# A change to a kernel

A Trainium2 kernel in Tile. Each change is traced through the code before it is run; then its result is given, and at the end why.

## The inputs

From the reference program:

~~~python
kernel_name = 'mk_prb_d1_jaxref_r2_1632b0'
~~~

The reference program's inputs, by name, type and shape:

~~~text
L0_attn_x: float32 [8, 1024, 512]
L0_attn_wq: float32 [512, 16, 32]
L0_attn_wk: float32 [512, 16, 32]
L0_attn_wv: float32 [512, 16, 32]
L0_attn_wo: float32 [512, 512]
L0_attn_omega: float32 [128, 32]
L0_attn_ln1_g: float32 [512]
L0_attn_ln1_b: float32 [512]
L0_attn_w1: float32 [512, 2048]
L0_attn_b1: float32 [2048]
L0_attn_w2: float32 [2048, 512]
L0_attn_b2: float32 [512]
L0_attn_ln2_g: float32 [512]
L0_attn_ln2_b: float32 [512]
L0_ffn_W_r: float32 [512, 512]
L0_ffn_W_k: float32 [512, 512]
L0_ffn_W_v: float32 [512, 512]
L0_ffn_mu_r: float32 [512]
L0_ffn_mu_k: float32 [512]
~~~

## The kernel

This version passes the check below.

~~~python
import heapq
import math
from contextlib import ExitStack
from itertools import islice
import concourse.bass as bass
import concourse.tile as tile
from concourse import mybir
from concourse._compat import with_exitstack
F32 = mybir.dt.float32
F16 = mybir.dt.float16
I32 = mybir.dt.int32
AF = mybir.ActivationFunctionType
ALU = mybir.AluOpType
AX = mybir.AxisListType
PSUM = bass.MemoryType.PSUM
DRAM = bass.MemoryType.DRAM
NB, S, D = 8, 1024, 512
H, HK, M = 16, 32, 128
FF = 2048
NG = 4
BLK = 512
XO = 16
NBK = NB * S // BLK
SX = 4.0
SW = 256.0
SV = 4.0
SU = 16.0
SG = 16.0
SKA = 4.0
KSC = 32.0 ** -0.25
EPSP = 0.375
LNA = math.log(EPSP / (1e-6 * 128.0 ** 0.5))
ZSUM = 2.0 ** 8
BF16 = mybir.dt.bfloat16
QLO = ['p', 'v', 'p', 'v']
BF16 = mybir.dt.bfloat16
NU = NB * 8
KPOOL = {"v", "skk", "e2", "ekh", "ekl", "kvp0", "kvp1", "kvp2", "kvp3", "kvb0", "kvb1", "kvb2", "kvb3",
         "xt", "nbL", "mvL", "mxk", "bik", "nsqk", "kvr", "kvz", "eps"}
CPOOL = {"xb", "mx4", "xs", "df", "xm", "kr", "rsg"}
QPOOL = {"xq", "skq", "eq", "pq", "nm", "rc", "ot", "oT", "mxq", "biq", "nsqq", "zq", "epq", "w1s"}
U2_BUFS = 6
WPOOL = {"v": 4, "q": 1}
LASTF = 10
CM0 = 7
TK = 72.55
TQ = 72.6
TC = 78.8
TM = 81.6
QT = (0.68, 0.77, 0.86, 0.95)
QDT = (0.27, 0.49)
QDF = (0.45, 0.75)
QF = (0.10, 0.30, 0.52, 0.90)
@with_exitstack
def block_kernel(ctx, tc, x, wq, wk, wv, wo, om3, ln1_g, ln1_b, w1, b1, w2, b2,
                 ln2_g, ln2_b, wr, wkk, wvv, mu_r, mu_k, out):
    nc = tc.nc
    dram = ctx.enter_context(tc.tile_pool(name="dram", bufs=1, space=DRAM))
    xn_d = [dram.tile([128, D], F32, name=f"xnd{i}") for i in range(NB * 8)]
    xt_d = [dram.tile([128, 2, 4, BLK], F16, name=f"xtd{i}") for i in range(NBK)]
    w1_d = [dram.tile([128, 2, 4, 128], F16, name=f"w1d{i}") for i in range(16)]
    w2_d = [dram.tile([128, 2, 512], F16, name=f"w2d{i}") for i in range(16)]
    z_d = [dram.tile([128, NG, 2, 4, 33], F16, name=f"zd{i}") for i in range(NB)]
    ep_d = [dram.tile([128, NG, 4, 33], F32, name=f"epd{i}") for i in range(NB)]
    ff_d = [dram.tile([128, D], F32, name=f"ffd{i}") for i in range(NB * 8)]
    pmm = ctx.enter_context(tc.tile_pool(name="pmm", bufs=2, space=PSUM))
    mem = {"n": 0}
    def mmt(shape, name):
        mem["n"] += 1
        if "px" in mem and mem["n"] % 3 == 0:
            return mem["px"].tile(shape, F32, name=name, tag="mm")
        return pmm.tile(shape, F32, name=name, tag="mm")
    wp = ctx.enter_context(tc.tile_pool(name="wA", bufs=1))
    sp = ctx.enter_context(tc.tile_pool(name="spA", bufs=2))
    low = ExitStack()
    early = ExitStack()
    proj = ExitStack()
    last = ExitStack()
    qctx = ExitStack()
    mctx = ExitStack()
    pools = {}
    P = {}
    pin = {"pe": None}
    def open_k():
        pools["wk"] = early.enter_context(tc.tile_pool(name="wK", bufs=1, side="right"))
        pools["k"] = early.enter_context(tc.tile_pool(name="spK", bufs=2, side="right"))
    def open_c():
        pools["wc"] = low.enter_context(tc.tile_pool(name="wC", bufs=1))
        pools["c"] = low.enter_context(tc.tile_pool(name="spC", bufs=2))
    def open_q():
        early.close()
        pools["wq"] = qctx.enter_context(tc.tile_pool(name="wQ", bufs=1, side="right"))
        pools["q"] = qctx.enter_context(tc.tile_pool(name="spQ", bufs=2, side="right"))
    def open_m():
        low.close()
        pools["wm"] = mctx.enter_context(tc.tile_pool(name="wM", bufs=1))
        pools["m"] = mctx.enter_context(tc.tile_pool(name="spM", bufs=2))
    def open_p():
        mem["px"] = proj.enter_context(tc.tile_pool(name="pmx", bufs=1, space=PSUM))
        pac = proj.enter_context(tc.tile_pool(name="pac", bufs=1, space=PSUM))
        ppj = proj.enter_context(tc.tile_pool(name="ppj", bufs=2, space=PSUM, side="right"))
        P["pj"] = (ppj, "pj", [128, 2, 4, 128])
        P["ac"] = (pac, "ac", [128, 512])
        mem["ac"] = pst("kac", "ac")
    def after(ins, name):
        tc.add_manual_dep(
            ins, name, mybir.DependencyInfo(mybir.DependencyClass.NoSync, mybir.DependencyReason.DATA),
            reason="issue order",
        )
    def chained(key, r):
        if key in pin:
            if pin[key]:
                after(r.ins, pin[key])
            pin[key] = r.ins.name
        return r
    def mm(*a, **k):
        return chained("pe", nc.tensor.matmul(*a, **k))
    def mm3(ps, stat, mov, sel_s, sel_m):
        n = 0
        for c in range(4):
            for a, w in ((0, 0), (0, 1), (1, 0)):
                mm(ps, sel_s(stat[a], c), sel_m(mov[w], c), start=(n == 0), stop=(n == 11))
                n += 1
    def tail_banks():
        pin["ex"] = None
        proj.close()
        del mem["px"]
        pS = last.enter_context(tc.tile_pool(name="pS", bufs=2, space=PSUM, reuse_waits="tile"))
        P["pj"] = (pS, "pS", [128, 1, 4, 128])
        P["ac"] = (pS, "pS", [128, 512])
        mem["acc"] = mctx.enter_context(
            tc.tile_pool(name="pacc", bufs=4, space=PSUM, side="right", reuse_waits="tile")
        )
    def end_banks():
        last.close()
        mem["pw"] = mctx.enter_context(tc.tile_pool(name="pw", bufs=2, space=PSUM, reuse_waits="tile"))
    def st(shape, dt, name, bufs=2, tag=None):
        tag = tag or name
        pool = pools["k"] if tag in KPOOL else pools["c"] if tag in CPOOL else pools["q"] if tag in QPOOL else sp
        return pool.tile(shape, dt, name=name, tag=tag, bufs=bufs)
    def sm_(shape, dt, name, bufs=2, tag=None):
        return pools["m"].tile(shape, dt, name=name, tag=tag or name, bufs=bufs)
    def pst(name, k):
        pool, tag, shape = P[k]
        return pool.tile(shape, F32, name=name, tag=tag)
    def pac_t(name, n, pat=None, at=None, **kw):
        t = pst(name, "ac")[:, 0:n] if at is None else mem["ac"][:, at:at + n]
        return t.rearrange(pat, **kw) if pat else t
    class Pinned:
        def __init__(self, eng, key):
            self.eng, self.key = eng, key
            pin[key] = None
        def __getattr__(self, nm):
            f = getattr(self.eng, nm)
            return lambda *a, **k: chained(self.key, f(*a, **k))
    dve, act, gps, spq = (
        Pinned(nc.vector, "dve"), Pinned(nc.scalar, "act"), Pinned(nc.gpsimd, "gps"), Pinned(nc.sync, "spq")
    )
    def us(t):
        return t / 15.4
    def stats(pool, t, mv, tag, bufs=2):
        bst = pool.tile([128, 6], F32, name="bst" + tag, tag="bst" + tag, bufs=bufs)
        dve.bn_stats(bst, t)
        dve.bn_aggr(mv, bst)
    def rsqrt(pool, mv, eps, tag, scale=1.0, bufs=2):
        n = mv.shape[1]
        def sm(nm):
            return pool.tile([128, n], F32, name=nm + tag, tag=nm + tag, bufs=bufs)
        v = sm("va")
        dve.tensor_scalar(v, mv[:, :, 1], eps, None, ALU.add)
        y = sm("rs")
        yi = y.bitcast(I32)
        dve.tensor_scalar(yi, v.bitcast(I32), 1, None, ALU.logical_shift_right)
        dve.tensor_scalar(yi, yi, -1, 0x5F3759DF, ALU.mult, ALU.add)
        w = sm("nw")
        dve.tensor_tensor(w, v, y, ALU.mult)
        dve.tensor_tensor(w, w, y, ALU.mult)
        dve.scalar_tensor_tensor(w, w, -10.0 / 3.0, w, ALU.add, ALU.mult)
        dve.scalar_tensor_tensor(y, w, 5.0, y, ALU.add, ALU.mult)
        kap = -3.0 * scale / 16.0
        dve.scalar_tensor_tensor(w, v, kap * 9.0 / 64.0, y, ALU.mult, ALU.mult)
        dve.tensor_tensor(w, w, y, ALU.mult)
        dve.scalar_tensor_tensor(y, w, -3.0 * kap, y, ALU.add, ALU.mult)
        return y
    def ln_stats(pool, ts, eps, tag, scale=1.0, bufs=2):
        n = len(ts)
        mv = pool.tile([128, n, 2], F32, name="mv" + tag, tag="mv" + tag, bufs=bufs)
        for i, t in enumerate(ts):
            stats(pool, t, mv[:, i, :], tag, bufs)
        y = rsqrt(pool, mv, eps, tag, scale, bufs)
        return [(mv[:, i, 0:1], y[:, i:i + 1]) for i in range(n)]
    ones16 = wp.tile([128, 128], F16)
    gps.memset(ones16, 1.0)
    zmean = wp.tile([128, 128], BF16)
    gps.memset(zmean, 1.0 / ZSUM)
    epsc = wp.tile([128, 1], F32)
    gps.memset(epsc, EPSP)
    oms = wp.tile([96, 128], F16)
    mur = wp.tile([128, 4], F32)
    muk = wp.tile([128, 4], F32)
    def consts():
        o3 = sp.tile([96, 128], F32, tag="e", bufs=4, name="o3")
        spq.dma_start(out=o3, in_=om3)
        omf = sp.tile([96, 128], F16, tag="e", bufs=4, name="omf")
        act.activation(omf, o3, AF.Copy, scale=SU)
        oml = sp.tile([96, 128], F16, tag="e", bufs=4, name="oml")
        dve.scalar_tensor_tensor(oml, o3, SU, omf, ALU.mult, ALU.subtract)
        dve.tensor_copy(oms[0:64, :], omf[0:64, :])
        dve.tensor_copy(oms[64:96, :], oml[64:96, :])
        spq.dma_start(out=mur, in_=mu_r)
        spq.dma_start(out=muk, in_=mu_k)
    W = {}
    WSRC = {"v": wv, "k": wk, "q": wq, "fk": wkk, "fr": wr, "fv": wvv, "o": wo}
    def load_w(nm):
        pool = pools["wk"] if nm in "vk" else wp if nm == "q" else pools["wq"] if nm == "o" else pools["wc"]
        wh = pool.tile([128, 4, 512], F16, name="wh" + nm)
        wl = pool.tile([128, 4, 512], F16, name="wl" + nm)
        W[nm] = (wh, wl)
        n = 4 if nm == "v" else 2
        for c0 in range(0, 4, n):
            sts = []
            for c in range(c0, c0 + n):
                t = sp.tile([128, 512], F32, name="wst", tag="e", bufs=4)
                spq.dma_start(out=t, in_=WSRC[nm][c * 128:(c + 1) * 128, :])
                sts.append(t)
            yield 0.35
            for c, t in zip(range(c0, c0 + n), sts):
                act.activation(wh[:, c, :], t, AF.Copy, scale=SW)
                if nm in WPOOL and c < WPOOL[nm]:
                    act.activation(t, t, AF.Copy, scale=SW)
                    gps.tensor_tensor(wl[:, c, :], t, wh[:, c, :], ALU.subtract)
                else:
                    dve.scalar_tensor_tensor(wl[:, c, :], t, SW, wh[:, c, :], ALU.mult, ALU.subtract)
                yield 0.1
    xblk = {}
    xbt = {}
    xst = {}
    xts = {}
    xmv = {}
    vt = {}
    stk = {}
    kst = {}
    nrm = {}
    qst = {}
    kvp = {}
    kvz = {}
    ots = {}
    zq = {}
    xq = {}
    def Lx(i):
        xt = xts[i] = st([128, D], F32, "xt", 6)
        spq.dma_start(out=xt, in_=x[i * 128:(i + 1) * 128, :])
    def Ls(i):
        n, k = divmod(i, 4)
        if k == 0:
            xmv[n] = st([128, 4, 2], F32, "mvL", 2)
        stats(pools["k"], xts[i], xmv[n][:, k, :], "L")
    def Lr(n):
        mv = xmv[n]
        y = rsqrt(pools["k"], mv, 1e-5, "L", SX)
        nb = st([128, 4], F32, "nbL", 2)
        dve.scalar_tensor_tensor(nb, mv[:, :, 0], -1.0, y, ALU.mult, ALU.mult)
        xst[n] = (nb, y)
    def Ln(b, j):
        blk = j // 4
        i = b * 8 + j
        if j % 4 == 0:
            xb = st([128, 2, 4, XO + BLK], F16, "xb", 3)
            if blk == 0:
                gps.memset(xb[:, :, :, XO - 1:XO], 0.0)
            else:
                gps.tensor_copy(
                    xb[:, :, :, XO - 1:XO], xbt[b, blk - 1][:, :, :, XO + BLK - 1:XO + BLK]
                )
            xbt[b, blk] = xb
            xblk[b, blk] = (xb[:, 0], xb[:, 1])
        xb = xbt[b, blk]
        tt = slice((j % 4) * 128 + XO, (j % 4) * 128 + XO + 128)
        xt = xts.pop(i)
        nb, rs = xst[i // 4]
        act.activation(xt, xt, AF.Identity, bias=nb[:, i % 4:i % 4 + 1], scale=rs[:, i % 4:i % 4 + 1])
        yield us(0.65)
        hl = st([128, 2, D], F16, "u2", U2_BUFS)
        act.copy(hl[:, 0, :], xt)
        yield us(0.75)
        gps.tensor_tensor(hl[:, 1, :], xt, hl[:, 0, :], ALU.subtract)
        yield us(2.6)
        spq.dma_start(
            out=xb[:, :, :, tt], in_=hl.rearrange("p z (c k) -> p (z c) k", c=4), transpose=True
        )
        spq.dma_start(out=xn_d[i], in_=xt)
    def xstore(b, blk):
        spq.dma_start(out=xt_d[b * 2 + blk], in_=xbt[b, blk][:, :, :, XO:XO + BLK])
    def V(b, j):
        xp = xblk[b, j // 4]
        tt = slice((j % 4) * 128 + XO, (j % 4) * 128 + XO + 128)
        ps = mmt([128, 512], "psv")
        mm3(ps, xp, W["v"], lambda t, c: t[:, c, tt], lambda t, c: t[:, c, :])
        p3 = ps.rearrange("p (h k) -> p h k", h=H)
        sc = SV / (SX * SW)
        yield us(2.7)
        v = st([128, H, 65], F16, "v", 7)
        vt[b, j] = v
        gps.memset(v[:, :, 32:33], 1.0)
        act.activation(v[:, :, 0:32], p3, AF.Copy, scale=sc)
        yield us(1.5)
        dve.scalar_tensor_tensor(v[:, :, 33:65], p3, sc, v[:, :, 0:32], ALU.mult, ALU.subtract)
    def proj_a(kind, b, u):
        blk, g = divmod(u, NG)
        ps = mmt([128, 512], "psu")
        gs = slice(g * 128, (g + 1) * 128)
        if kind == "k":
            mov, tsl = xblk[b, blk], slice(XO, XO + BLK)
        else:
            if g == 0:
                xq[b, blk] = st([128, 2, 4, BLK], F16, "xq", 1)
                spq.dma_start(out=xq[b, blk], in_=xt_d[b * 2 + blk])
            t = xq[b, blk]
            mov, tsl = (t[:, 0], t[:, 1]), slice(0, BLK)
        mm3(ps, W[kind], mov, lambda t, c: t[:, c, gs], lambda t, c: t[:, c, tsl])
        sc = KSC * SU / (SX * SW)
        if kind == "k":
            yield us(2.65)
        u2 = st([128, 2, BLK], F16, "u2", U2_BUFS)
        act.activation(u2[:, 0, :], ps, AF.Copy, scale=sc)
        if kind == "k":
            yield us(1.2)
        dve.scalar_tensor_tensor(u2[:, 1, :], ps, sc, u2[:, 0, :], ALU.mult, ALU.subtract)
        if kind == "k":
            yield us(1.2)
        ud = dram.tile([128, 2, BLK], F16, name="ud", tag="ud" + kind, bufs=8)
        spq.dma_start(out=ud, in_=u2)
        stk[kind, b, u] = ud
        uT = st([128, 2, 4, 128], F16, "u2", U2_BUFS)
        spq.dma_start(out=uT, in_=u2.rearrange("p z (t k) -> p (z t) k", t=4), transpose=True)
        nrm[kind, b, u] = uT
    def norm(kind, b, u):
        uT = nrm[kind, b, u]
        uu = st([128, 4, 4, 32], F32, "e", 4)
        gps.tensor_tensor(uu.rearrange("p t h k -> p t (h k)"), uT[:, 0], uT[:, 1], ALU.add)
        uu = uu.rearrange("p t h k -> p (t h) k")
        if kind == "k":
            yield us(4.0)
        act.activation(uu, uu, AF.Square, scale=1.0 / SU)
        if kind == "k":
            yield us(6.0)
        sq = st([128, 16], F32, "sq")
        dve.tensor_reduce(sq, uu, AX.X, ALU.add)
        nsq = st([128, 16], F32, "nsq" + kind, 3)
        dve.tensor_scalar(nsq, sq, -0.5, LNA, ALU.mult, ALU.add)
        nrm[kind, b, u] = nsq
    def proj_l(kind, b, u):
        ud = stk[kind, b, u]
        sk = st([96, 4, BLK], F16, "sk" + kind, 2)
        for r, z in ((0, 0), (32, 1), (64, 0)):
            spq.dma_start(
                out=sk[r:r + 32, :, :], in_=ud[:, z, :].rearrange("(j k) t -> k j t", j=4)
            )
        stk[kind, b, u] = sk
    def exps(kind, b, u, t0, nt, e):
        sk, nsq = stk[kind, b, u], nrm[kind, b, u]
        pj = pst("pj", "pj")
        for w in range(nt):
            for h in range(4):
                mm(
                    pj[:, w, h, :], sk[:, h, (t0 + w) * 128:(t0 + w + 1) * 128], oms, start=True, stop=True
                )
        n = nt * 4
        mx = st([128, n], F32, "mx" + kind, 4)
        dve.tensor_reduce(mx, pj[:, 0:nt].rearrange("p w h m -> p (w h) m"), AX.X, ALU.max)
        bi = st([128, n], F32, "bi" + kind, 4)
        dve.scalar_tensor_tensor(
            bi, mx, -1.0 / (SU * SU), nsq[:, t0 * 4:t0 * 4 + n], ALU.mult, ALU.add
        )
        for w in range(nt):
            for h in range(4):
                chained("ex", act.activation(
                    e[:, w, h, :], pj[:, w, h, :], AF.Exp, bias=bi[:, w * 4 + h:w * 4 + h + 1],
                    scale=1.0 / (SU * SU),
                ))
    def KB(b, u, p):
        sk, nsq = stk["k", b, u], nrm["k", b, u]
        e = st([128, 2, 4, 128], F32, "e2", 2)
        pj = pst("pj", "pj")
        for w in range(2):
            for h in range(4):
                mm(
                    pj[:, w, h, :], sk[:, h, (p * 2 + w) * 128:(p * 2 + w + 1) * 128], oms, start=True, stop=True
                )
        yield us(1.0)
        mx = st([128, 8], F32, "mxk", 4)
        dve.tensor_reduce(mx, pj.rearrange("p w h m -> p (w h) m"), AX.X, ALU.max)
        yield us(1.3)
        bi = st([128, 8], F32, "bik", 4)
        dve.scalar_tensor_tensor(bi, mx, -1.0 / (SU * SU), nsq[:, p * 8:p * 8 + 8], ALU.mult, ALU.add)
        yield us(1.5 if p == 0 else 4.4)
        for w in range(2):
            for h in range(4):
                act.activation(
                    e[:, w, h, :], pj[:, w, h, :], AF.Exp, bias=bi[:, w * 4 + h:w * 4 + h + 1],
                    scale=1.0 / (SU * SU),
                )
            yield us(1.45)
        eh = st([128, 2, 4, 128], F16, "ekh", 3)
        el = st([128, 2, 4, 128], F16, "ekl", 3)
        act.activation(eh, e, AF.Identity, bias=epsc)
        yield us(5.5)
        dve.scalar_tensor_tensor(el, e, EPSP, eh, ALU.add, ALU.subtract)
        kst[b, u, p] = (eh, el)
    def KC(b, u):
        blk, g = divmod(u, NG)
        ac = pac_t("ackv", 260, "p (h k) -> p h k", at=0, h=4)
        for t in range(4):
            eh, el = kst[b, u, t // 2]
            v = vt[b, blk * 4 + t]
            for h in range(4):
                hh = g * 4 + h
                mm(
                    ac[:, h, :], eh[:, t % 2, h, :], v[:, hh, :], start=(t == 0 and h == 0), stop=False,
                    skip_group_check=True,
                )
                mm(
                    ac[:, h, 0:33], el[:, t % 2, h, :], v[:, hh, 0:33], start=False,
                    stop=(t == 3 and h == 3), skip_group_check=True,
                )
        yield us(2.5)
        if blk == 0:
            kp = st([128, 4, 65], F32, f"kvp{g}", 1)
            dve.tensor_copy(kp, ac)
            kvp[b, g] = kp
        else:
            kt = kvp[b, g]
            dve.tensor_tensor(kt, kt, ac, ALU.add)
        if blk:
            zb = st([128, 4], BF16, f"kvb{g}", 1)
            dve.tensor_copy(zb, kt[:, :, 32:33].rearrange("p h o -> p (h o)"))
            yield us(0.9)
            gps.tensor_tensor(kt[:, :, 0:32], kt[:, :, 0:32], kt[:, :, 33:65], ALU.add)
            kvz[b, g] = (kt, zb)
    def KD(b, g):
        kt, zb = kvz[b, g]
        sm = pac_t("acs", 4, at=500)
        mm(sm, zmean, zb, start=True, stop=True)
        yield us(8.6)
        rz = st([128, 4], F32, "kvr", 2)
        dve.reciprocal(rz, sm)
        kn = kt[:, :, 0:33]
        dve.tensor_tensor(kn, kn, rz[:, :, None].to_broadcast([128, 4, 33]), ALU.mult)
        z = st([128, 2, 4, 33], F16, "kvz", 2)
        dve.tensor_copy(z[:, 0], kn)
        dve.tensor_tensor(z[:, 1], kn, z[:, 0], ALU.subtract)
        kvz[b, g] = z
    def KE(b, g):
        z = kvz[b, g]
        sm = pac_t("acs", 132, "p (h k) -> p h k", at=320, h=4)
        mm(sm, ones16, z[:, 0], start=True, stop=False)
        mm(sm, ones16, z[:, 1], start=False, stop=True)
        yield us(1.3)
        ep = st([128, 4, 33], F32, "eps", 2)
        act.activation(ep, sm, AF.Copy, scale=EPSP)
        yield us(2.5)
        spq.dma_start(out=z_d[b][:, g], in_=z)
        spq.dma_start(out=ep_d[b][:, g], in_=ep)
    mixd = {}
    kact = {}
    rr = {}
    def mix(bk, p):
        b, blk = divmod(bk, 2)
        hh, ll = xblk[b, blk]
        if p == 0:
            mixd[bk] = {nm: st([128, 2, 4, BLK], F16, "mx4", 4) for nm in "kr"}
        xm = {nm: st([128, 2, BLK], F32, "xm", 2) for nm in "kr"}
        o = XO - 1
        for w in range(2):
            c = p * 2 + w
            xs = st([128, BLK + 1], F32, "xs", 1)
            gps.tensor_tensor(xs, hh[:, c, o:o + BLK + 1], ll[:, c, o:o + BLK + 1], ALU.add)
            yield us(1.5)
            df = st([128, BLK], F32, "df", 1)
            gps.tensor_tensor(df, xs[:, 1:BLK + 1], xs[:, 0:BLK], ALU.subtract)
            yield us(4.0)
            for nm, mu in (("k", muk), ("r", mur)):
                dve.scalar_tensor_tensor(
                    xm[nm][:, w], df, mu[:, c:c + 1], xs[:, 0:BLK], ALU.mult, ALU.add
                )
                yield us(1.2)
        yield us(1.2)
        cs = slice(p * 2, p * 2 + 2)
        for nm in "kr":
            m = mixd[bk][nm]
            act.copy(m[:, 0, cs, :], xm[nm])
            yield us(3.2)
            dve.tensor_tensor(m[:, 1, cs, :], xm[nm], m[:, 0, cs, :], ALU.subtract)
            yield us(0.4)
    def ffn_k(bk, d):
        if d == 0:
            kact[bk] = st([128, 2, 4, BLK], F16, "kx4", 4, "mx4")
        k4 = kact[bk]
        m = mixd[bk]["k"]
        ps = mmt([128, BLK], "psk")
        ds = slice(d * 128, (d + 1) * 128)
        mm3(ps, W["fk"], (m[:, 0], m[:, 1]), lambda t, c: t[:, c, ds], lambda t, c: t[:, c, :])
        yield us(3.2)
        kr = st([128, BLK], F32, "kr", 2)
        act.activation(kr, ps, AF.Relu, scale=SKA ** 0.5 / (SX * SW))
        yield us(0.8)
        act.activation(kr, kr, AF.Square)
        yield us(0.8)
        act.copy(k4[:, 0, d, :], kr)
        yield us(0.8)
        gps.tensor_tensor(k4[:, 1, d, :], kr, k4[:, 0, d, :], ALU.subtract)
    def ffn_r(bk, t):
        m = mixd[bk]["r"]
        ps = mmt([128, 512], "psr")
        tt = slice(t * 128, (t + 1) * 128)
        mm3(ps, (m[:, 0], m[:, 1]), W["fr"], lambda a, c: a[:, c, tt], lambda a, c: a[:, c, :])
        yield us(3.2)
        r = st([128, 512], F32, "rsg", 2)
        act.activation(r, ps, AF.Tanh, scale=0.5 / (SX * SW))
        rr[bk, t] = r
    def ffn_o(bk, t):
        k4 = kact[bk]
        ps = mmt([128, 512], "psf")
        tt = slice(t * 128, (t + 1) * 128)
        mm3(ps, (k4[:, 0], k4[:, 1]), W["fv"], lambda a, c: a[:, c, tt], lambda a, c: a[:, c, :])
        yield us(3.2)
        r = rr[bk, t]
        dve.scalar_tensor_tensor(r, r, 1.0, ps, ALU.add, ALU.mult)
        yield us(4.2)
        spq.dma_start(out=ff_d[bk * 4 + t], in_=r)
    def QB(b, u, t):
        if t == 0:
            qst[b, u] = []
        if u == 0 and t == 0:
            z = st([128, NG, 2, 4, 33], F16, "zq", 2)
            spq.dma_start(out=z, in_=z_d[b])
            ep = st([128, NG, 4, 33], F32, "epq", 2)
            spq.dma_start(out=ep, in_=ep_d[b])
            zq[b] = (z, ep)
        e = st([128, 1, 4, 128], F32, "e", 4)
        exps("q", b, u, t, 1, e)
        e = e[:, 0]
        eq = st([128, 2, 4, 128], F16, "eq", 3)
        act.copy(eq[:, 0], e)
        eng = nc.vector if QLO[t] == "v" else nc.gpsimd
        eng.tensor_tensor(eq[:, 1], e, eq[:, 0], ALU.subtract)
        pq = st([128, 2, 4, 128], F16, "pq", 4)
        spq.dma_start(out=pq, in_=eq.rearrange("p z h m -> p (z h) m"), transpose=True)
        qst[b, u].append(pq)
    def QD(b, u, p):
        blk, g = divmod(u, NG)
        zt, et = zq[b]
        z, ep = zt[:, g], et[:, g]
        if p == 0:
            ots[b, u] = st([128, 4, 128], F32, "ot", 2)
        ot = ots[b, u]
        ac = pac_t("acn", 264, "p (w h k) -> p w h k", w=2, h=4)
        for w in range(2):
            pq = qst[b, u][p * 2 + w]
            for h in range(4):
                for a, c in ((0, 0), (0, 1), (1, 0)):
                    mm(
                        ac[:, w, h, :], pq[:, a, h, :], z[:, c, h, :], start=(a + c == 0), stop=(a == 1),
                        skip_group_check=True,
                    )
        nm = st([128, 2, 4, 33], F32, "nm", 2)
        dve.tensor_tensor(
            nm.rearrange("p w h k -> p w (h k)"),
            ac.rearrange("p w h k -> p w (h k)"),
            ep.rearrange("p h k -> p (h k)")[:, None, :].to_broadcast([128, 2, 132]),
            ALU.add,
        )
        rc = st([128, 8], F32, "rc", 3)
        dve.reciprocal(rc, nm[:, :, :, 32:33].rearrange("p w h o -> p (w h o)"))
        dve.tensor_tensor(
            ot[:, p * 2:p * 2 + 2, :].rearrange("p w (h k) -> p (w h) k", h=4),
            nm[:, :, :, 0:32].rearrange("p w h k -> p (w h) k"),
            rc[:, :, None].to_broadcast([128, 8, 32]),
            ALU.mult,
        )
    def QE(b, u):
        ot = ots[b, u]
        o2 = st([128, 2, 4, 128], F16, "u2", U2_BUFS)
        act.copy(o2[:, 0], ot)
        gps.tensor_tensor(o2[:, 1], ot, o2[:, 0], ALU.subtract)
        oT = st([128, 2, 4, 128], F16, "oT", 6)
        spq.dma_start(out=oT, in_=o2.rearrange("p z t k -> p (z t) k"), transpose=True)
        ots[b, u] = (oT[:, 0], oT[:, 1])
    x1T = {}
    x1s = {}
    gel = {}
    accs = {}
    w1t = {}
    cst = {}
    w2t = {}
    def bvec(src, name):
        t = pools["wm"].tile([128, D], F32, name=name, tag=name, bufs=1)
        spq.dma_start(out=t, in_=src[None, :].to_broadcast([128, D]))
        cst[name] = t
    def mlp_consts():
        bvec(ln1_g, "g1")
        bvec(ln1_b, "be1")
        b1t = cst["b1"] = pools["wm"].tile([128, 16], F32, name="b1t")
        spq.dma_start(out=b1t, in_=b1)
        bvec(b2, "bb2")
        w2t[0] = pools["wm"].tile([128, 16, 512], F16, name="w2h")
        w2t[1] = pools["wm"].tile([128, 16, 512], F16, name="w2l")
    def split_mlp(k):
        fc = k // 2
        stg = st([128, 512], F32, "e", 4)
        if k % 2 == 0:
            src = w1[:, fc * 128:(fc + 1) * 128].rearrange("(c p) k -> p c k", p=128)
            dst = w1_d[fc].rearrange("p z c k -> p z (c k)")
            spq.dma_start(out=stg.rearrange("p (c k) -> p c k", c=4), in_=src)
        else:
            dst = w2_d[fc]
            spq.dma_start(out=stg, in_=w2[fc * 128:(fc + 1) * 128, :])
        yield us(4.5)
        hl = st([128, 2, 512], F16, "u2", U2_BUFS)
        act.activation(hl[:, 0], stg, AF.Copy, scale=SW)
        yield us(0.8)
        act.activation(stg, stg, AF.Copy, scale=SW)
        yield us(0.8)
        gps.tensor_tensor(hl[:, 1], stg, hl[:, 0], ALU.subtract)
        yield us(4.0)
        spq.dma_start(out=dst, in_=hl)
    def get_w1(n, fc):
        t = w1t[n, fc] = st([128, 2, 4, 128], F16, "w1s", 4)
        spq.dma_start(out=t, in_=w1_d[fc])
    def load_w2(fc):
        for z in range(2):
            spq.dma_start(out=w2t[z][:, fc, :], in_=w2_d[fc][:, z])
    XSC = SV * SW
    def O(n, t):
        b, blk = divmod(n, 2)
        i = n * 4 + t
        xn = sm_([128, D], F32, "xn", 2)
        spq.dma_start(out=xn, in_=xn_d[i])
        ps = mmt([128, 512], "pso")
        o4 = [[ots[b, blk * 4 + c][z] for c in range(4)] for z in range(2)]
        mm3(ps, o4, W["o"], lambda a, c: a[c][:, t, :], lambda t, c: t[:, c, :])
        x1 = sm_([128, D], F32, "x1", 10)
        dve.scalar_tensor_tensor(x1, xn, XSC / SX, ps, ALU.mult, ALU.add)
        x1s.setdefault(n, []).append(x1)
    def stats1(n):
        x1s[n] = list(zip(x1s[n], ln_stats(pools["m"], x1s[n], 1e-6 * XSC * XSC, "P", bufs=2)))
    def pre(n, t):
        if t == 0:
            x1T[n] = sm_([128, 2, 4, BLK], F16, "x1b", 2)
        tt = slice(t * 128, (t + 1) * 128)
        x1, (mean, rs) = x1s[n][t]
        dve.scalar_tensor_tensor(x1, x1, mean, cst["g1"], ALU.subtract, ALU.mult)
        dve.scalar_tensor_tensor(x1, x1, rs, cst["be1"], ALU.mult, ALU.add)
        hl = st([128, 2, D], F16, "u2", U2_BUFS)
        act.activation(hl[:, 0, :], x1, AF.Copy, scale=SX)
        dve.scalar_tensor_tensor(hl[:, 1, :], x1, SX, hl[:, 0, :], ALU.mult, ALU.subtract)
        spq.dma_start(
            out=x1T[n][:, :, :, tt], in_=hl.rearrange("p z (c k) -> p (z c) k", c=4), transpose=True
        )
        gps.tensor_tensor(x1, x1, cst["bb2"], ALU.add)
    def mlp1(n, fc):
        if "pw" in mem and fc % 2:
            ps = mem["pw"].tile([128, BLK], F32, name="psw1", tag="w1")
        else:
            ps = mmt([128, BLK], "psw0")
        w, xt = w1t[n, fc], x1T[n]
        mm3(ps, (w[:, 0], w[:, 1]), (xt[:, 0], xt[:, 1]), lambda a, c: a[:, c, :], lambda a, c: a[:, c, :])
        g = sm_([128, BLK], F32, "g", 2)
        chained("ex", act.activation(
            g, ps, AF.Gelu, scale=1.0 / (SX * SW), bias=cst["b1"][:, fc:fc + 1]
        ))
        if n == NBK - 1 and fc >= LASTF:
            gg = st([128, 2, BLK], F16, "gg", 6, "oT")
        else:
            gg = sm_([128, 2, BLK], F16, "gg", 5)
        dve.tensor_scalar(gg[:, 0], g, SG, None, ALU.mult)
        dve.scalar_tensor_tensor(gg[:, 1], g, SG, gg[:, 0], ALU.mult, ALU.subtract)
        gel[n, fc] = gg
    def mlp2(n, fc, ts=range(4)):
        gg = gel[n, fc]
        for t in ts:
            if fc == 0:
                accs[n, t] = mem["acc"].tile([128, 512], F32, name="acc", tag="acc")
            a = accs[n, t]
            tt = slice(t * 128, (t + 1) * 128)
            mm(a, gg[:, 0, tt], w2t[0][:, fc, :], start=(fc == 0), stop=False)
            mm(a, gg[:, 0, tt], w2t[1][:, fc, :], start=False, stop=False)
            mm(a, gg[:, 1, tt], w2t[0][:, fc, :], start=False, stop=(fc == 15))
    fins = {}
    def fin_a(n, tt=range(4)):
        for t in tt:
            y = x1s[n][t][0]
            dve.scalar_tensor_tensor(y, accs[n, t], 1.0 / (SG * SW), y, ALU.mult, ALU.add)
            fins[n, t] = y
    def fin_s(n, tt=range(4)):
        if n == 0:
            bvec(ln2_g, "g2")
            bvec(ln2_b, "be2")
        ys = [fins[n, t] for t in tt]
        for t, y, ms in zip(tt, ys, ln_stats(pools["m"], ys, 1e-6, "F", bufs=2)):
            fins[n, t] = (y, *ms)
    def fin_b(n, t):
        y, mean, rs = fins[n, t]
        i = n * 4 + t
        f = sm_([128, 512], F32, "xf", 3)
        spq.dma_start(out=f, in_=ff_d[i])
        xi = sm_([128, 512], F32, "xf", 3)
        spq.dma_start(out=xi, in_=x[i * 128:(i + 1) * 128, :])
        gps.tensor_tensor(xi, xi, cst["be2"], ALU.add)
        dve.scalar_tensor_tensor(xi, f, 0.5 / (SKA * SW), xi, ALU.mult, ALU.add)
        dve.scalar_tensor_tensor(y, y, mean, cst["g2"], ALU.subtract, ALU.mult)
        dve.scalar_tensor_tensor(y, y, rs, xi, ALU.mult, ALU.add)
        spq.dma_start(out=out[i * 128:(i + 1) * 128, :], in_=y)
    ev = []
    def at(tau, f, *a):
        ev.append((tau, len(ev), f, a))
    def unpin():
        for key in ("act", "dve", "gps", "spq"):
            pin.pop(key, None)
    open_k()
    open_c()
    open_p()
    at(-8.0, load_w, "v")
    at(-3.2, load_w, "k")
    at(-3.6, consts)
    for nm, tau in (("fk", 1.6), ("fr", 3.2), ("fv", 4.8)):
        at(tau, load_w, nm)
    for i in range(NU):
        b, u = divmod(i, 8)
        at(i - 5 + us(0.5) if i > 5 else -9, Lx, i)
        at(i - 4 + us(4.9) if i > 3 else -7, Ls, i)
        if u % 4 == 0:
            at(i - 1 + us(7.3) if i else -6, Lr, i // 4)
        at(i + us(3.3) if i > 3 else -5 + 0.1 * i, Ln, b, u)
        if u % 4 == 3:
            at(i + 1.5, xstore, b, u // 4)
        at(i + 3 + us(9.45), V, b, u)
        at(i + 4 + us(2.56), proj_a, "k", b, u)
        at(i + 4 + us(10.6), proj_l, "k", b, u)
        at(i + 4 + us(12.6), norm, "k", b, u)
        at(i + 5 + us(9.0), KB, b, u, 0)
        at(i + 5 + us(14.56), KB, b, u, 1)
        at(i + 7 + us(7.7), KC, b, u)
        if u >= 4:
            at(i + 8 + us(2.53), KD, b, u - 4)
            at(i + 9 + us(7.65 if b < NB - 1 else 0.0), KE, b, u - 4)
    GR = [("k", 0), ("k", 1), ("k", 2), ("k", 3), ("r", 0), ("r", 1), ("o", 0), ("o", 1), ("r", 2),
          ("r", 3), ("o", 2), ("o", 3)]
    spots = [c + us(o) for c in range(CM0, CM0 + 71) for o in (0.0, 5.12, 12.0)]
    spots = [t for k, t in enumerate(spots) if k % 10 != 9]
    for bk in range(NBK):
        for k, (nm, a) in enumerate(GR):
            tau = spots[bk * 12 + k]
            if k == 0:
                for p in range(2):
                    at(tau - 2.9 + 1.3 * p, mix, bk, p)
            at(tau, {"k": ffn_k, "r": ffn_r, "o": ffn_o}[nm], bk, a)
    for k in range(32):
        at(12.3 + 1.5 * k, split_mlp, k)
    at(TK, unpin)
    at(TK, open_q)
    at(TQ - 4.95, load_w, "q")
    at(TQ + 2.05, load_w, "o")
    for i in range(NU):
        b, u = divmod(i, 8)
        s = TQ + i
        e = 0.45 if 0 < i < TM - TQ else 0
        at(s + 0.31 - e, proj_a, "q", b, u)
        at(s + 0.32 - e, proj_l, "q", b, u)
        at(s + 0.96 - e, norm, "q", b, u)
        for t in range(4):
            at(s + 1 + (QT if s + 1 >= TM else QF)[t], QB, b, u, t)
        for p in range(2):
            at(s + 2 + (QDT if s + 2 >= TM else QDF)[p], QD, b, u, p)
        at(s + 2.60 + (0.2 if s + 2 < TM else 0), QE, b, u)
    at(TC, open_m)
    at(TC, mlp_consts)
    at(TM - 0.05, tail_banks)
    at(TM + 4 * NBK - 5.0, end_banks)
    for n in range(NBK):
        for t in range(4):
            at(TQ + 4 * n + 6 + (t // 2 if n else 0.3 * (t // 2)) + 0.50 + 0.01 * (t % 2), O, n, t)
            at(TQ + 4 * n + (8.1 if n else 7.3) + 0.15 * t, pre, n, t)
        at(TQ + 4 * n + (7.9 if n else 7.2), stats1, n)
        for fc in range(16):
            s = TM + 4 * n + fc // 4
            tau = s + (0.0, 0.09, 0.40, 0.58)[fc % 4]
            if n == 0:
                at(tau - 1.0 if fc > 3 else TM - 5.0 + fc, get_w1, n, fc)
                at(tau - 0.8, load_w2, fc)
            else:
                at(tau - 0.4, get_w1, n, fc)
            at(tau, mlp1, n, fc)
            if n == NBK - 1 and fc >= LASTF:
                continue
            k = fc % 4
            if k == 0:
                at(s + 0.78, mlp2, n, fc)
            elif k == 1:
                at(s + 0.87, mlp2, n, fc)
            else:
                at(s + 1 + (0.18, 0.70)[k - 2], mlp2, n, fc)
        if n < NBK - 1:
            at(TM + 4 * n + 4.705, fin_a, n)
            at(TM + 4 * n + 5.10, fin_s, n)
            for t in range(4):
                at(TM + 4 * n + 5.2 + 0.2 * t, fin_b, n, t)
        else:
            for t in range(4):
                for fc in range(LASTF, 16):
                    at(TM + 4 * n + 4.0 + 0.1 * t, mlp2, n, fc, (t,))
                at(TM + 4 * n + 4.0 + 0.1 * t, fin_a, n, (t,))
                at(TM + 4 * n + 4.0 + 0.1 * t, fin_s, n, (t,))
                at(TM + 4 * n + 4.0 + 0.1 * t, fin_b, n, t)
    todo = [(tau, k, f, a) for tau, k, f, a in ev]
    heapq.heapify(todo)
    seq = len(ev)
    while todo:
        tau, k, f, a = heapq.heappop(todo)
        g = f(*a) if callable(f) else f
        if g is not None:
            d = next(g, None)
            if d is not None:
                heapq.heappush(todo, (tau + d, seq, g, ()))
                seq += 1
    last.close()
    mctx.close()
    qctx.close()
_INS = [
    "x", "wq", "wk", "wv", "wo", "om3", "ln1_g", "ln1_b", "w1", "b1", "w2", "b2",
    "ln2_g", "ln2_b", "wr", "wkk", "wvv", "mu_r", "mu_k",
]
def kernel(**inputs):
    import numpy as np
    import concourse.bacc as bacc
    from concourse.bass_utils import run_bass_kernel_spmd
    a = {k: np.asarray(v) for k, v in inputs.items()}
    A = lambda n: a["L0_attn_" + n]
    Fn = lambda n: a["L0_ffn_" + n]
    data = {
        "x": A("x").reshape(NB * S, D),
        "wq": A("wq").reshape(D, D),
        "wk": A("wk").reshape(D, D),
        "wv": A("wv").reshape(D, D),
        "wo": A("wo"),
        "om3": np.concatenate([A("omega").T] * 3, axis=0),
        "ln1_g": A("ln1_g"),
        "ln1_b": A("ln1_b"),
        "w1": A("w1"),
        "b1": A("b1").reshape(16, 128).T,
        "w2": A("w2"),
        "b2": A("b2"),
        "ln2_g": A("ln2_g"),
        "ln2_b": A("ln2_b"),
        "wr": Fn("W_r").T,
        "wkk": Fn("W_k").T,
        "wvv": Fn("W_v").T,
        "mu_r": Fn("mu_r").reshape(4, 128).T,
        "mu_k": Fn("mu_k").reshape(4, 128).T,
    }
    nc = bacc.Bacc("TRN2", target_bir_lowering=False, num_devices=1)
    arrays, args = {}, []
    for name in _INS:
        v = np.ascontiguousarray(data[name])
        arrays[f"in_{name}"] = v
        args.append(
            nc.dram_tensor(f"in_{name}", v.shape, mybir.dt.from_np(v.dtype), kind="ExternalInput").ap()
        )
    args.append(nc.dram_tensor("out_0", (NB * S, D), F32, kind="ExternalOutput").ap())
    with tile.TileContext(nc, schedule_with_timeline_sim=True) as tc:
        block_kernel(tc, *args)
    r = run_bass_kernel_spmd(nc, [arrays], core_ids=[0])
    return r.results[0]["out_0"].reshape(NB, S, D)
~~~

## The check

Each version is built for the chip and then run in the instruction-level simulator with its race detector on. The run must end, and the outputs must be finite and agree with the reference within bounds. A version can fail by a data race, a semaphore race, a deadlock, NaN or inf, wrong values, a read of memory that it has not written, or a refusal by the build. The simulator fills memory that was never written with NaN and refuses most reads of bytes that still belong to an earlier tile. Tile gives a tile its slot at its first write; tiles of one tag take their slots in the order in which the code first writes them, while other ready work may be reordered; a deadlock over slots is found when the kernel is built.

## Change 1, to the kernel above

~~~diff
--- before.py
+++ after.py
@@ -42,7 +42,7 @@
 U2_BUFS = 6
 WPOOL = {"v": 4, "q": 1}
 LASTF = 10
-CM0 = 7
+CM0 = 6
 TK = 72.55
 TQ = 72.6
 TC = 78.8
@@ -746,14 +746,14 @@
             at(i + 9 + us(7.65 if b < NB - 1 else 0.0), KE, b, u - 4)
     GR = [("k", 0), ("k", 1), ("k", 2), ("k", 3), ("r", 0), ("r", 1), ("o", 0), ("o", 1), ("r", 2),
           ("r", 3), ("o", 2), ("o", 3)]
-    spots = [c + us(o) for c in range(CM0, CM0 + 71) for o in (0.0, 5.12, 12.0)]
-    spots = [t for k, t in enumerate(spots) if k % 10 != 9]
+    spots = [c + us(o) for c in range(CM0, CM0 + 72) for o in (0.0, 5.12, 12.0)]
+    spots = [t for k, t in enumerate(spots) if k % 9 != 8]
     for bk in range(NBK):
         for k, (nm, a) in enumerate(GR):
             tau = spots[bk * 12 + k]
             if k == 0:
                 for p in range(2):
-                    at(tau - 2.9 + 1.3 * p, mix, bk, p)
+                    at(tau - 2.7 + 1.25 * p, mix, bk, p)
             at(tau, {"k": ffn_k, "r": ffn_r, "o": ffn_o}[nm], bk, a)
     for k in range(32):
         at(12.3 + 1.5 * k, split_mlp, k)
~~~

### Trace

1. Hunks in order.
 - `CM0` goes from 7 to 6: the channel-mix slots start one tau earlier.
 - `spots` spans 72 integers and drops `k % 9 == 8` instead of `k % 10 == 9`. This moves `ffn_k`, `ffn_r` and `ffn_o`, which use the PSUM tag `mm` and the tags `kr`, `rsg` and `mx4`.
 - `mix` starts at `tau - 2.7 + 1.25 * p` (was `- 2.9 + 1.3 * p`), touching `xb`, `xs`, `df`, `xm` and `mx4`. No shape changes.

2. Does `spots[bk * 12 + k]` stay in range? The largest index is 191. 72*3 = 216 and 24 are dropped, leaving 192. The old list had 213 - 21 = 192. The last kept k is 214, at 77 + 5.12/15.4 = 77.33. In range.

3. Block starts. Kept index 12bk is raw k = 12bk + floor(1.5bk). For bk = 2m tau is 6+9m; for bk = 2m+1 it is 10.332+9m. `mix(bk,0)` therefore starts at 3.3+9m or 7.632+9m.

4. Is `xb` written before `mix` reads it? `Ln` issues its transpose at 4us after its start. Block 0 is done at about -4.44, against 3.3. Block 1's last `Ln` starts at 7.214 and transposes at 7.474, against 7.632: later by 0.158. For m=1 the pairs are 11.474/12.3 and 15.474/16.632; for bk=15, 63.474/70.632. The read `o:o + BLK + 1` is columns 15..527 of 528, and column 15 is written when `xb` is created. Every producer precedes.

5. Does `xb` with 3 buffers get reclaimed before `mix` ends? Reads of it end at p=1, w=1, at tau-1.45+7.9us = tau-0.937. Block n+3 is first written at 4n+12.214. n=0: 5.06 against 12.21. n=11: 54.40 against 56.21. n=12: 59.06 against 60.21. No pinned `gps` write waits on a later read.

6. Are weights ready for the earlier start? `load_w("fk")` from 1.6 writes its last chunk at 2.6, `fr` at 4.2, `fv` at 5.8. The first `ffn_k` is at 6.0, `ffn_r` at 7.33, `ffn_o` at 8.0. `muk` and `mur` load at -3.6, ahead of 3.3. Closed.

7. Inside `mix`, the low half for "k" of p=1 lands at tau-1.45+20.2us (1.312) = tau-0.138, before `ffn_k(bk,0)` at tau. The "r" low half lands at tau+0.096, and `ffn_r(bk,0)` is the fifth spot, over one tau later. The margin shrank from 0.288 but stays positive.

8. `xm` has 2 buffers and both p take two. Relative to p=0's start, p=0 last reads k at 1.312 and r at 1.545. p=1 first writes k at 1.25+0.357 = 1.607 and r at 1.685. `xs` and `df` (one buffer) are last read by p=0 at 14.6us = 0.948, before 1.25. The narrower 1.25 gap still holds.

9. `mx4`, 4 buffers, first-write order k0, r0, a0, k1, r1, a1, k2. r1 takes k0's slot at 10.332-1.362 = 8.97; `ffn_k(0,3)` is at 7.0. a1 takes r0's at 10.64; `ffn_r(0,3)` is kept index 9, k=10, at 9.33. k2 takes a0's at 15-1.596 = 13.40; `ffn_o(0,3)`, k=12, is at 10.0. The pattern repeats every 9 tau.

10. PSUM `mm`: two banks plus every third tile in `pmx`, so a bank returns after three tiles. In us within a tau, first write to last reader: ffn 0-3.2, proj 2.56-6.41, ffn 5.12-8.32, V 9.45-13.65, ffn 12.0-15.2. At most two overlap. Dropping a spot only shifts the rotation. After `TQ` the q projections have no yields, so their readers directly follow.

11. `kr`, two buffers, lives 2.4us against a 3.4us minimum spacing. `rsg`: `ffn_o(0)` ends with its DMA at 7.4us; `ffn_r(2)`, two spots on, writes at least 8.5+3.2 = 11.7us later. Both clear.

12. Pool ends. The last `ffn_o` starts at 77.33 and ends at 77.81; `open_m` closes `low` at 78.8. `mix(15,1)` runs 71.88 to 73.43 across `unpin` at 72.55, where only issue-order edges vanish and tile dependencies remain. `ff_d` is read only after `TM`.

13. Forecast: no slot wait points at a later instruction in pinned order, and no read precedes its write. The Trainium skill's VectorE and PSUM rules meet no new operand. The riskiest access is `mix(1,0)` reading the new block at 7.632, closed by the `Ln` transpose traced at 7.474. The version should pass.

Verdict before the run: it passes the check (chance of passing: 93 in 100).

### Result

The version passed the check. It also gave the right result on a Trainium2 chip.

## Why change 1 passed

A near version read memory that it had not written, or went out of bounds:

~~~text
RuntimeError: Attempt to read data for sbuf tensor xb_524 (id: 81) accessed memory that's partially uninitialized
~~~

From that version to this one:

~~~diff
--- before.py
+++ after.py
@@ -754,5 +754,5 @@
             if k == 0:
                 for p in range(2):
-                    at(tau - 2.9 + 1.3 * p, mix, bk, p)
+                    at(tau - 2.7 + 1.25 * p, mix, bk, p)
             at(tau, {"k": ffn_k, "r": ffn_r, "o": ffn_o}[nm], bk, a)
     for k in range(32):
~~~

The riskiest spot is `mix(1,0)`, which reads `xb` for block 1. Its last 128 columns come only from the transposing DMA in `Ln(0,7)`. That event starts at 7 + 3.3/15.4 = 7.214, and its yields of 0.65, 0.75 and 2.6 us put the transpose at 7.474. With `CM0 = 6` and `k % 9 != 8`, index 12 is raw spot 13, so tau is 10.332. `at(tau - 2.7 + 1.25 * p, mix, bk, p)` then starts the read at 7.632, which is 0.158 after the write is emitted.

The near version kept `tau - 2.9`, so it read at 7.432, which is 0.042 before the transpose. Its first `gps.tensor_tensor(xs, hh[...], ll[...], ALU.add)` spans columns that no instruction had yet written. The message says `xb_524` is "partially uninitialized". It names no block, so block 1 is the likely one: it is the only block whose read precedes its last transpose. In the kernel before the change, tau for that block was 11.332 and the read came at 8.432.

The rule comes from the code plus the message: events are emitted in tau order, and a read emitted before its writer has nothing to depend on. The tighter `1.25` still leaves `xm` safe, since block half 1 first writes "k" at 1.607 against a last read at 1.312.

The trace in hindsight. The forecast was right. Step 4 decided it, with 7.474 against 7.632, and the near version's failure confirms that this comparison is the live one. Step 7 has one false number: "lands at tau+0.096". The value is 23.8/15.4 - 1.45 = 0.095, which changes nothing. The other recounted figures hold: 192 spots, last spot 77.33, `xb` reuse 59.06 against 60.21, and the `xm` and `rsg` margins. Step 5 counts only the reads of `mix`: for block 0, `proj_a("k", 0, 3)` still reads `xb` at 7.17, after 5.06, but well before 12.21, so the slot order holds. Step 9 worked only bk = 0. For the other parity, a2 is first written at 15.31 after `ffn_r(1,3)` at 13.78, so it also closes. The result settles the slot-order and PSUM rotation doubts of steps 5 and 8 to 11, in the simulator and on the chip run reported. No step rested on left-out lines.

To carry over. When a change moves a consumer earlier in a kernel emitted by time-ordered events, compute the producer's last write including its yields, and compare it with the consumer's start for the blocks where the lead is smallest, here block 1.
